# A change to a kernel

A Trainium2 kernel in raw Bass. Each change is traced through the code before it is run; then its result is given, and at the end why.

## The inputs

The reference program's inputs, by name, type and shape:

~~~text
x: float32 [16, 64, 512]
ctx_1024: float32 [16, 1601, 512]
mask_1x1xSxS2_ik0: int32 [1, 1, 64, 1601]
L0_xattn_w_q: float32 [512, 512]
L0_xattn_w_k: float32 [512, 512]
L0_xattn_w_v: float32 [512, 512]
L0_xattn_w_o: float32 [512, 512]
L0_attn_w_qkv: float32 [512, 1536]
L0_attn_b_qkv: float32 [1536]
L0_attn_a_q: float32 [32, 16]
L0_attn_b_q: float32 [16, 32]
L0_attn_a_v: float32 [32, 16]
L0_attn_b_v: float32 [16, 32]
L0_attn_w_proj: float32 [512, 512]
L0_attn_b_proj: float32 [512]
L0_ffn_wg1: float32 [512, 128]
L0_ffn_bg1: float32 [128]
L0_ffn_wg2: float32 [128, 40]
L0_ffn_bg2: float32 [40]
L0_ffn_We: float32 [20, 512, 512]
L0_ffn_be: float32 [20, 512]
~~~

## The kernel

This version passes the check below. Parts that the changes do not touch are left out, as marked.

~~~python
import concourse.bass as bass
from concourse import mybir
from contextlib import ExitStack
class Tally:
    def __init__(self, sem):
        self.sem, self.n = sem, 0
    def on(self, ins):
        self.n += 1
        ins.then_inc(self.sem, 1)
        return ins
def perceiver(nc, t, out):
    f32, f32r, i32, u32 = mybir.dt.float32, mybir.dt.float32r, mybir.dt.int32, mybir.dt.uint32
    ALU, ACT, AX = mybir.AluOpType, mybir.ActivationFunctionType, mybir.AxisListType
    NB, D, T, CW, PW, NC_, E, X8 = 16, 512, 1024, 416, 96, 4, 20, 15
    EPS = 1e-5
    SCALE = 32.0 ** -0.5
    R, X, EARLY, SPLIT, RW = 8, 6, 4, 9, D + 4
    LAST = E + X8
    root = ExitStack()
    with root:
        def sem(name):
            return root.enter_context(nc.semaphore(name))
        def sb(name, shape, dt=f32, es=root):
            return es.enter_context(nc.sbuf_tensor(name, shape, dt))
        banks = root.enter_context(nc.psum_tensor("bank", [128, 8, 512], f32))
        pb = [banks[:, i, :] for i in range(8)]
        scores, turned = banks[:, 4:8, 0:CW], banks[:, 4:8, CW:CW + 64]
        scores2, turned2 = banks[:, 4:8, 0:256].rearrange("p j (t k) -> p j t k", t=4), banks[:, 4:6, 256:512]
        cst = sb("cst", [128, 384])
        x_sb = sb("x_sb", [128, 8, D])
        stats = sb("stats", [128, 8, 6])
        mv = sb("mv", [128, 8, 2])
        rstd = sb("rstd", [128, 8])
        ident = cst[:, 0:128]
# ... lines 35 to 39 left out
        raw = sb("raw", [128, 2, 4, D])
        wh = [[sb(f"wh0{j}", [128, 4, D], f32r) for j in range(2)]]
        mbd = sb("mbd", [128, 2, 128])
# ... lines 43 to 69 left out
        xn = sb("xn", [128, 2, D], f32, first)
        first.close()
        second = ExitStack()
        pp = sb("pp", [128, 8 * D + PW], f32, second)
# ... lines 74 to 78 left out
        xu = [sb(f"xu{j}", [128, 4, T], f32r) for j in range(2)]
        wh.append([sb(f"wh1{j}", [128, 4, D], f32r) for j in range(2)])
        bro = sb("bro", [128, D + 4 * 4 + 40])
        g1 = [sb(f"g1{j}", [128, 4, 128], f32r) for j in range(2)]
        gw = sb("gw", [128, 24])
        nbias = sb("nbias", [128, 8])
        bproj, bcol, bg2 = bro[:, 0:D], bro[:, D:D + 16], bro[:, D + 16:D + 36]
        mid = ExitStack()
        kT = sb("kT", [128, 4, T], f32, mid)
        wh.append([sb(f"wh2{j}", [128, 4, D], f32r, mid) for j in range(2)])
        v2 = sb("v2", [128, 8, D], f32, mid)
# ... lines 90 to 98 stand in the diff
        be = sb("be", [E, D])
        hT = sb("hT", [128, T])
        pr = sb("pr", [128, 8, E])
# ... lines 102 to 108 left out
        sel = mbd[:, :, :].rearrange("p j n -> p (j n)")[:, 0:8 * E].rearrange("p (i e) -> p i e", e=E)
# ... lines 110 to 120 left out
        cs2 = sb("cs2", [128, 676])
        wr = sb("wr", [128, 6, 4, D])
        xi = sb("xi", [128, 6, RW])
# ... lines 124 to 130 stand in the diff
        xo = [xflat[1][:, j * 1024:(j + 1) * 1024].rearrange("p (h k n) -> p h k n", h=2, k=4) for j in range(2)]
        wraws = [raw[:, r] for r in range(2)] + [wr[:, r] for r in range(6)]
        wsplit = [[v[:, :, :] for v in wh[1]], [v[:, :, :] for v in wh[0]],
                  [xflat[0][:, j * 2048:(j + 1) * 2048].rearrange("p (k n) -> p k n", k=4) for j in range(2)]]
        upper, ones = cs2[:, 0:128], cs2[:, 128:256]
        tri, ks, e128, esh, jg = cs2[0:E, 256:296], cs2[0:E, 300:307], cs2[:, 320:340], cs2[:, 340:360], \
            cs2[0:1, 360:660]
        place_of = cs2[:, 660:676].bitcast(u32).rearrange("p (c i) -> p c i", c=2)
# ... lines 139 to 146 stand in the diff
        S = {n: sem(n) for n in names}
        d_we = [sem(f"d_we{i}") for i in range(R)]
        d_xi = [sem(f"d_xi{i}") for i in range(X)]
# ... lines 150 to 152 left out
        d_raw = (S["d_raw0"], S["d_raw1"])
# ... lines 154 to 159 left out
        def turn4(pe, bank, of, n=128):
# ... lines 161 to 163 left out
        def kview(bank):
            return bank[:, :].rearrange("p (k n) -> p k n", k=4)
# ... lines 166 to 178 left out
        uses = [("q", m) for m in range(4)] + [("k", g) for g in range(4)] + [("q", 4 + m) for m in range(4)]
# ... lines 180 to 203 left out
        def tensor(pe):
# ... lines 205 to 283 left out
            def spread(n):
                pe.wait_ge(S["v_o"], n)
                for p8 in range(8):
                    half, j = divmod(p8, 4)
# ... lines 288 to 371 left out
            def weight_lora(j, k):
# ... lines 373 to 375 left out
                last.then_inc(S["p_wl"], 1)
# ... lines 377 to 381 left out
            def project(i, w, bank):
                for k in range(4):
                    last = mm3(pe, bank[:, :], [v[:, k, i * 128:(i + 1) * 128] for v in xu],
                               [v[:, k, :] for v in w], k == 0, k == 3)
                return last
            def out_tile(i):
                if i % 2:
                    pe.wait_ge(S["g_h"], i // 2 - 1)
                else:
                    pe.wait_ge(S["v_h"], EARLY + i // 2 - 1)
                pe.wait_ge(*before("o", i))
                project(i, wh[0], pb[bank_of("o", i)]).then_inc(S["p_o"], 1)
            def turn_norm(i):
                pe.wait_ge(S["a_nx"], i + 1)
                if i >= 2:
                    pe.wait_ge(S["v_n2"], i - 1)
                elif i == 1:
                    pe.wait_ge(S["v_wl"], 1)
                turn4(pe, pb[3 + i % 2], lambda k: xall[:, i, k * 128:(k + 1) * 128]).then_inc(S["p_n"], 1)
            def queries2(hf, m):
                pe.wait_ge(S["v_n2"], 4 * hf + 4)
                pe.wait_ge(S["v_wl"], 4)
                pe.wait_ge(*before("qd", 4 * hf + m))
                feature_major(m, hf, wh[1], pb[bank_of("qd", 4 * hf + m)]).then_inc(S["p_qd"], 1)
            def keys2(hf, m):
                pe.wait_ge(S["v_w2"], 1)
                pe.wait_ge(*before("kT", 4 * hf + m))
                feature_major(m, hf, wh[2], pb[bank_of("kT", 4 * hf + m)]).then_inc(S["p_kT"], 1)
# ... lines 410 to 416 stand in the diff
                weight_lora(0, k)
            pe.wait_ge(S["s_bar"], BARRIER)
            out_tile(4)
            out_tile(5)
            turn_norm(0)
# ... lines 422 to 432 stand in the diff
            turn_norm(3)
            out_tile(7)
            for m in range(4):
                queries2(0, m)
# ... lines 437 to 460 stand in the diff
                            for j in range(4):
                                r, n, g = slice(32 * j, 32 * j + 32), 64 * (2 * i + b2), 2 * half + c
                                last = pe.matmul(scores2[64 * c:64 * c + 64, j, 2 * half + b2, :], q2[r, g, n:n + 64],
                                                 kT[r, g, n:n + 64], start=True, stop=True)
                last.then_inc(S["p_sc"], 1)
            def a_turn(i):
                for h in range(2):
                    pe.wait_ge(S["g_p2"], 2 * i + h + 1)
                    if i:
                        pe.wait_ge(S["a_t2"], 2 * i - 1 + h)
                    for j in range(4):
                        last = pe.transpose(pb[2 + h][:, j * 128:(j + 1) * 128],
                                            p2[i % 2][:, 4 * h + j].rearrange("p b k -> p (b k)"), ident)
# ... lines 474 to 501 stand in the diff
                    pe.wait_ge(S["a_nx"], 8 + i + 1)
                    pe.wait_ge(*before("n2", i))
                    turn4(pe, pb[bank_of("n2", i)], lambda k: xrow[:, i, k * 128:(k + 1) * 128]).then_inc(S["p_n2"], 1)
                else:
                    pe.wait_ge(S["v_g1"], 1)
                    pe.wait_ge(S["v_n2"], 8 + 4 * i + 4)
                    pe.wait_ge(*before("g1", i))
                    for k in range(4):
                        last = mm3(pe, pb[bank_of("g1", i)][:, :], [w[:, k, :] for w in g1],
                                   [v[:, k, i * 512:(i + 1) * 512] for v in xu], k == 0, k == 3)
                    last.then_inc(S["p_g1"], 1)
            for step in range(STEPS):
# ... lines 514 to 577 left out
            for j in range(X8):
                guards.append(pe.If(more > j))
                guards[-1].__enter__()
# ... lines 581 to 605 stand in the diff
            n = place.index(((what, i), bank[what, i]))
            for use, b in reversed(place[:n]):
                if b == bank[what, i]:
                    return read(*use)
            return S["s_bar"], BARRIER
        def last_of(b):
            return read(*[use for use, at in place if at == b][-1])
        def we_split(eng, n):
            eng.wait_ge(S["a_we"], n + 1)
            if n in (0, 2):
                eng.wait_ge(S["g_we"], n // 2 + 1)
            else:
                eng.wait_ge(S["v_we"], 1 if n == 1 else n - 1)
        def scalar(act):
            def copy(dst, src):
                return act.activation(dst, src, ACT.Copy)
            def weight_hi(dst, src, arrived):
                act.wait_ge(*arrived)
                copy(dst[0][:, :, :], src).then_inc(S["a_w"], 1)
            def turn_x(i):
# ... lines 626 to 628 left out
                copy(xt[0][:, :, (i % 4) * 128:(i % 4 + 1) * 128], kview(pb[5 + i % 2])).then_inc(S["a_xt"], 1)
            def context(n):
# ... lines 631 to 635 left out
                copy(chi[:, :, columns(n)], craw[:, :, :]).then_inc(S["a_ctx"], 1)
            def k_part(n, g):
# ... lines 638 to 640 left out
                copy(kk[:, g, :], at("k", 4 * n + g)[:, 0:CW]).then_inc(S["a_k"], 1)
            def queries(hf):
                for m in range(4):
                    act.wait_ge(S["p_q"], 4 * hf + m + 1)
                    copy(qc[:, m, hf * 512:(hf + 1) * 512], at("q", 4 * hf + m)[:, :]).then_inc(S["a_q"], 1)
# ... lines 646 to 648 left out
            def redo():
                act.drain().then_inc(S["s_redo"], 1)
                for i in range(EARLY):
                    act.wait_ge(S["s_redo"], REDONE + 4 * i)
                    early_hi(i).then_inc(S["s_redo"], 1)
            def cross(seg):
                for n in range(16 * seg, 16 * seg + NB + 1):
# ... lines 656 to 676 left out
                    def value(j):
# ... lines 678 to 684 left out
                        copy(vv[:, j % 4, :], at("v", j)[:, :]).then_inc(S["a_v"], 1)
                    for g in range(4):
                        if g % 2 == 0:
                            value(made(n) + g // 2)
                        for p8 in (2 * g, 2 * g + 1):
                            b = n - 16 * seg
                            bias = nmn[:, s, p8:p8 + 1] if seg else nm[:, b, p8:p8 + 1]
# ... lines 692 to 701 left out
                    if not seg and 0 <= n - SPLIT < EARLY:
                        act.wait_ge(S["v_o"], 2 * (n - SPLIT) + 2)
                        early_hi(n - SPLIT).then_inc(S["a_h"], 1)
# ... lines 705 to 722 left out
            for seg in range(1, NC_):
                guards.append(act.If(count > seg))
# ... lines 725 to 729 left out
                guards.pop().__exit__(None, None, None)
            act.drain().then_inc(S["s_bar"], 1)
# ... lines 732 to 740 stand in the diff
                act.activation(q2[:, m, hf * 512:(hf + 1) * 512], pb[bank_of("qd", 4 * hf + m)][:, :], ACT.Identity,
                               bias=bl[:, m:m + 1]).then_inc(S["a_qd"], 1)
            def keys2(hf, m):
                act.wait_ge(S["p_kT"], 4 * hf + m + 1)
                act.activation(kT[:, m, hf * 512:(hf + 1) * 512], pb[bank_of("kT", 4 * hf + m)][:, :], ACT.Identity,
                               bias=bcol[:, 4 + m:5 + m]).then_inc(S["a_kT"], 1)
            def first_hi(i):
                dst = xu[0][:, :, i * 128:(i + 1) * 128].rearrange("p c (b q) -> p c b q", b=2)
# ... lines 749 to 757 stand in the diff
                act.activation(dst, x_sb[:, i, :], ACT.Identity, bias=nbias[:, i:i + 1],
                               scale=rstd[:, i:i + 1]).then_inc(S["a_nx"], 1)
            def norm_hi(i):
                act.wait_ge(S["p_n"], i + 1)
                copy(xu[0][:, :, i * 128:(i + 1) * 128], kview(pb[3 + i % 2])).then_inc(S["a_n"], 1)
            for i in range(EARLY, 8):
# ... lines 764 to 766 left out
            norm(0, 0, xall[:, 0, :])
            norm(1, 1, xall[:, 1, :])
            weight_lora(0, 2)
# ... lines 770 to 775 stand in the diff
            norm(5, 5, xall[:, 5, :])
            norm_hi(2)
            norm_hi(3)
            norm(6, 6, xall[:, 6, :])
            norm(7, 7, xall[:, 7, :])
            queries2(0, 0)
# ... lines 782 to 803 stand in the diff
                    act.wait_ge(S["p_g1"], 2)
                else:
                    act.wait_ge(S["p_y"], n - 2)
                copy(wsplit[n % 3][0], wraws[n % R]).then_inc(S["a_we"] if n < E else S["a_wx"], 1)
            def gelu(hf):
                act.wait_ge(S["d_g1"], 32)
                act.wait_ge(S["p_g1"], hf + 1)
# ... lines 811 to 859 stand in the diff
            for h in range(2):
                act.wait_ge(S[f"d_s0{h}"], 64)
                copy(xrow[:, 4 * h:4 * h + 4, D:D + 1], mg[:, 4 * h:4 * h + 4, 1:2])
                act.activation(xrow[:, 4 * h:4 * h + 4, D + 1:D + 2].bitcast(u32),
                               place_of[:, 1, 4 * h:4 * h + 4].unsqueeze(2), ACT.Copy).then_inc(S["a_mk"], 1)
            def turn_tokens(n):
# ... lines 866 to 872 left out
                copy(xo[0][:, n % 2], kview(pb[5 + n % 2])).then_inc(S["a_xo"], 1)
            def block_of(n):
# ... lines 875 to 887 left out
                act.activation(yo[n % 4], pb[3 + n % 2][:, :], ACT.Identity,
                               scale=xi[:, n % X, D:D + 1]).then_inc(S["a_y"], 1)
# ... lines 890 to 900 left out
        def vector(dve):
            own = Tally(S["v_own"])
            def rest(dst, src, hi):
                return dve.tensor_tensor(dst, src, hi.bitcast(f32), ALU.subtract)
            def weight_lo(dst, src, n):
                dve.wait_ge(S["a_w"], n)
                rest(dst[1][:, :, :], src, dst[0][:, :, :]).then_inc(S["v_w"], 1)
# ... lines 908 to 911 left out
            def variance(i, n):
                dve.wait_ge(own.sem, own.n)
                dve.tensor_scalar(rstd[:, i:i + n], mv[:, i:i + n, 1], EPS, None, ALU.add).then_inc(S["v_var"], 1)
            def norm(i, dst):
                return dve.tensor_scalar(dst, x_sb[:, i, :], mv[:, i, 0:1], rstd[:, i:i + 1], ALU.subtract, ALU.mult)
# ... lines 917 to 953 left out
            def turn_x(i):
                dve.wait_ge(S["a_xt"], i + 1)
                pv, c = kview(pb[5 + i % 2]), slice((i % 4) * 128, (i % 4 + 1) * 128)
# ... lines 957 to 1020 left out
            def cross(seg):
# ... lines 1022 to 1024 left out
                for n in range(16 * seg, 16 * seg + NB + 1):
# ... lines 1026 to 1054 left out
                    for p8 in range(8):
# ... lines 1056 to 1070 left out
                        if p8 % 2 and seg:
                            c = slice(p8 - 1, p8 + 1)
                            dve.wait_ge(S["v_max"], 8 * n + p8 + 1)
                            dve.tensor_tensor(cor[:, s, c], nmn[:, s, c], nm[:, b, c],
                                              ALU.subtract).then_inc(S["v_cor"], 1)
# ... lines 1076 to 1104 left out
            for j in range(2):
                dve.tensor_tensor(mbd[:, j, :], mbd[:, j, :], ident, ALU.add).then_inc(S["v_lora"], 1)
# ... lines 1107 to 1129 left out
            def stat(i):
# ... lines 1131 to 1134 left out
                own.on(dve.tensor_scalar(rstd[:, i:i + 1], mv[:, i:i + 1, 1], EPS, None, ALU.add))
                dve.tensor_scalar(nbias[:, i:i + 1], mv[:, i:i + 1, 0], -1.0, None, ALU.mult).then_inc(S["v_r"], 1)
            def first_lo(i):
                dve.wait_ge(S["a_h"], i + 1)
                hi, lo = [v[:, :, i * 128:(i + 1) * 128].rearrange("p c (b q) -> p c b q", b=2) for v in xu]
# ... lines 1140 to 1146 stand in the diff
                dve.tensor_scalar(q2[:, m, hf * 512:(hf + 1) * 512], pb[bank_of("qd", 4 * hf + m)][:, :],
                                  bl[:, m:m + 1], None, ALU.add).then_inc(S["v_qd"], 1)
            def norm_lo(i):
                dve.wait_ge(S["a_n"], i + 1)
                c = slice(i * 128, (i + 1) * 128)
                rest(xu[1][:, :, c], kview(pb[3 + i % 2]), xu[0][:, :, c]).then_inc(S["v_n2"], 1)
# ... lines 1153 to 1162 stand in the diff
                dve.wait_ge(S["v_x1"], i + 1)
                stat(i)
# ... lines 1165 to 1174 left out
            out_add(4)
            out_add(5)
# ... lines 1177 to 1201 stand in the diff
                own.on(dve.tensor_reduce(mx2[:, s, :].rearrange("p (j t) -> p j t", j=4), scores2, AX.X, ALU.max))
                dve.wait_ge(own.sem, own.n)
                if i >= 2:
                    dve.wait_ge(S["p_t2"], 2 * (i - 2) + 2)
                mx = mx2[:, s, :].rearrange("p (j h b) -> p j h b", j=4, h=2)
                for h in range(2):
# ... lines 1208 to 1222 stand in the diff
                    own.on(dve.tensor_reduce(ls2[:, i % 3, :], p2[i % 2].rearrange("p t b k -> p (t b) k"), AX.X,
# ... lines 1224 to 1231 stand in the diff
                                      ALU.add).then_inc(S["v_x2"], 1)
                    dve.wait_ge(S["v_x2"], i + 1)
# ... lines 1234 to 1249 stand in the diff
            def we_lo(n):
                dve.wait_ge(S["a_we"] if n < E else S["a_wx"], n + 1 if n < E else n - E + 1)
                dve.tensor_tensor(wsplit[n % 3][1], wraws[n % R], wsplit[n % 3][0].bitcast(f32),
                                  ALU.subtract).then_inc(S["v_we"] if n < E else S["v_wx"], 1)
            we_lo(1)
            def chain(ins):
                own.on(ins)
# ... lines 1257 to 1260 left out
            chain(dve.tensor_tensor(pr[:, :, :], lg, bg2.unsqueeze(1).to_broadcast(wide), ALU.add))
            chain(dve.tensor_reduce(sg[:, :], pr[:, :, :], AX.X, ALU.max))
            dve.tensor_tensor(pr[:, :, :], pr[:, :, :], sg[:, :].unsqueeze(2).to_broadcast(wide),
                              ALU.subtract).then_inc(S["v_lg"], 1)
# ... lines 1265 to 1282 left out
            dve.tensor_tensor(sel[:, :, :], m12[:, 0, :, :], m12[:, 1, :, :], ALU.add).then_inc(S["v_sel"], 1)
            dve.wait_ge(S["v_sel"], 1)
            dve.tensor_reduce(pre[:, 8, :], sel[:, :, :].rearrange("p i e -> p e i"), AX.X,
                              ALU.add).then_inc(S["v_pre"], 1)
            dve.memset(pre[:, 0, :], 0.0)
            own.on(dve.tensor_copy(pre[:, 1, :], sel[:, 0, :]))
            for i in range(1, 7):
                dve.wait_ge(own.sem, own.n)
                ins = dve.tensor_tensor(pre[:, i + 1, :], pre[:, i, :], sel[:, i, :], ALU.add)
                if i < 6:
                    own.on(ins)
                else:
                    ins.then_inc(S["v_pre"], 1)
# ... lines 1296 to 1299 left out
            dve.tensor_scalar(orep[:, :], ones[0:E, :], sm[0:E, 9:10], None, ALU.mult).then_inc(S["v_orep"], 1)
# ... lines 1301 to 1322 left out
            dve.tensor_tensor(gt[:, :, :], gt[:, :, :], pr[:, :, :], ALU.mult).then_inc(S["v_gt"], 1)
# ... lines 1324 to 1355 left out
            for n, i in enumerate(BY_DVE):
                dve.wait_ge(d_ga[i], 16)
                for c in range(2):
                    if c:
                        dve.wait_ge(S["v_out"], 2 * n + 1)
                    dve.tensor_tensor(x_sb[:, i, :], x_sb[:, i, :], yga[:, i, c, :], ALU.add).then_inc(S["v_out"], 1)
        BY_DVE, BY_POOL = (0, 2, 3, 5, 7), (1, 4, 6)
        def gpsimd(pool):
# ... lines 1364 to 1374 left out
            def redo():
                pool.drain().then_inc(S["s_redo"], 1)
            def cross(seg):
                for n in range(16 * seg, 16 * seg + NB):
                    for p8 in range(8):
                        pool.wait_ge(S["v_rl"], 4 * n + p8 // 2 + 1)
                        pool.tensor_scalar(frame(p8), frame(p8), rl[:, n % 2, p8:p8 + 1], None,
                                           ALU.mult).then_inc(S["g_pn"], 1)
# ... lines 1383 to 1401 left out
            def first_lo(i):
                pool.wait_ge(S["a_h"], i + 1)
                hi, lo = [v[:, :, i * 128:(i + 1) * 128].rearrange("p c (b q) -> p c b q", b=2) for v in xu]
                pool.tensor_tensor(lo, acct[:, 2 * i:2 * i + 2, :].rearrange("p b (c q) -> p c b q", c=4),
                                   hi.bitcast(f32), ALU.subtract).then_inc(S["g_h"], 1)
            own = Tally(S["g_ln"])
            def factors(n, i):
                pool.wait_ge(S["v_r"], n + 1)
                alone(pool.tensor_tensor(rstd[:, i:i + 1], rstd[:, i:i + 1], cst[:, 140:141], ALU.pow))
                pool.tensor_tensor(nbias[:, i:i + 1], nbias[:, i:i + 1], rstd[:, i:i + 1],
                                   ALU.mult).then_inc(S["g_r"], 1)
            first_lo(5)
            factors(0, 0)
            factors(1, 1)
            first_lo(7)
            for i in range(2, 8):
                factors(i, i)
            pool.wait_ge(S["d_par"], 32)
            for i in range(8):
# ... lines 1421 to 1438 stand in the diff
                        ins = pool.tensor_tensor(wsplit[0][1][:, k, :], wraws[0][:, k, :],
                                                 wsplit[0][0][:, k, :].bitcast(f32), ALU.subtract)
                    if i == 7:
                        ins.then_inc(S["g_we"], 1)
            pool.wait_ge(S["a_we"], 3)
            pool.wait_ge(d_we[2], 16)
            pool.tensor_tensor(wsplit[2][1], wraws[2], wsplit[2][0].bitcast(f32), ALU.subtract).then_inc(S["g_we"], 1)
# ... lines 1446 to 1472 left out
            for n, i in enumerate(BY_POOL):
                pool.wait_ge(d_ga[i], 16)
                for c in range(2):
                    if c:
                        pool.wait_ge(S["g_out"], 2 * n + 1)
                    pool.tensor_tensor(x_sb[:, i, :], x_sb[:, i, :], yga[:, i, c, :], ALU.add).then_inc(S["g_out"], 1)
        cleared = [(7 * j, 7) for j in range(5)]
        Z_ALL = 16 * (4 * len(cleared) + 1)
        def sync(sp):
# ... lines 1482 to 1486 left out
            sp.dma_start(raw[:, 0], t["wq"]).then_inc(d_raw[0], 16)
            sp.dma_start(x_sb[:, 4:8, :], xv[4:8].rearrange("i p d -> p i d")).then_inc(d_x[1], 16)
            sp.dma_start(raw[:, 1], t["wk"]).then_inc(d_raw[1], 16)
# ... lines 1490 to 1507 left out
            def cross(seg, chunk):
                if seg == 1:
                    sp.wait_ge(S["p_o"], EARLY)
# ... lines 1511 to 1513 left out
                for b in range(NB - 1):
                    context(16 * seg + b + 1, b + 1, chunk)
                    if seg == 0 and b == 2:
                        sp.wait_ge(S["g_zero"], 1)
                        for first_, n_ in cleared:
                            for k in range(4):
                                sp.dma_start(t["xg"][first_ * 128:(first_ + n_) * 128,
                                                     k * 128:(k + 1) * 128].rearrange("(a p) n -> p a n", p=128),
                                             zero[:, :].unsqueeze(1).to_broadcast([128, n_, 128])).then_inc(
                                    S["d_z"], 16)
                        sp.dma_start(t["xg"][:, D:RW], t["empty"]).then_inc(S["d_z"], 16)
                    if seg == 0 and b == 4:
                        sp.wait_ge(S["v_w"], 3)
                        sp.dma_start(raw[:, 0], t["wo"]).then_inc(d_raw[0], 16)
                    if seg == 0 and b == 5:
                        sp.dma_start(raw[:, 1], t["w2q"]).then_inc(d_raw[1], 16)
                    if seg == 0 and b == 7:
                        sp.wait_ge(S["v_w"], 4)
                        sp.dma_start(raw[:, 0], t["w2k"]).then_inc(d_raw[0], 16)
# ... lines 1533 to 1536 left out
            sp.dma_start(raw[:, 0], t["wv"]).then_inc(d_raw[0], 16)
# ... lines 1538 to 1545 left out
            while guards:
                if len(guards) == 1:
                    sp.drain().then_inc(S["s_redo"], 1)
                    sp.wait_ge(S["s_redo"], BARRIER)
                    sp.dma_start(x_sb[:, 0:EARLY, :], xv[0:EARLY].rearrange("i p d -> p i d")).then_inc(S["s_redo"], 16)
# ... lines 1551 to 1555 left out
            sp.wait_ge(S["p_wl"], 4)
            sp.dma_start(raw[:, 1], t["w2v"]).then_inc(d_raw[1], 16)
            sp.wait_ge(S["v_w2"], 1)
            sp.dma_start(raw[:, 0], t["wproj"]).then_inc(d_raw[0], 16)
            def load_weight(n):
                if n >= LAST:
                    return
                r = n % R
# ... lines 1564 to 1572 stand in the diff
                    sp.dma_start(wraws[r], t["We"][n]).then_inc(d_we[r], 16)
                else:
                    expert = sp.value_load(ji[0:1, n - E:n - E + 1], min_val=0, max_val=E - 1)
                    sp.dma_start(wraws[r], t["We"][bass.ds(expert, 1)].rearrange(
                        "a p k n -> (a p) k n")).then_inc(d_we[r], 16)
            sp.wait_ge(S["p_n"], 8)
# ... lines 1579 to 1585 stand in the diff
                load_weight(n)
            load_weight(R + 1)
# ... lines 1588 to 1645 left out
def kernel(**inputs):
# ... lines 1647 to 1651 left out
    NC, CW, K = 4, 416, 1601
# ... lines 1653 to 1726 left out
~~~

## The check

Each version is built for the chip and then run in the instruction-level simulator with its race detector on. The run must end, and the outputs must be finite and agree with the reference within bounds. A version can fail by a data race, a semaphore race, a deadlock, NaN or inf, wrong values, a read of memory that it has not written, or a refusal by the build. The simulator fills memory that was never written with NaN and refuses most reads of bytes that still belong to an earlier tile. The race detector takes semaphore waits and drains, with what follows from them, as order. Queue order serves between TensorE's matmuls and transposes, except in the row-tile case below; on another engine it does not order a compute instruction's write after an earlier compute instruction's read, whatever the distance. It also counts as data races, when nothing orders them, two engines on one PSUM bank and 32-partition quadrant, reads included; two matmuls from different row tiles of one tiling mode into one bank and quadrant; and two Pool instructions in which different Q7 cores both read or both write the same 16 partitions, the cores being counted from each operand's start partition. A wait on an engine's compute instruction covers its earlier compute instructions. Most reads of SBUF or PSUM bytes last written under another tensor's name are refused, padding included.

## Change 1, to the kernel above

~~~diff
--- before.py
+++ after.py
@@ -90,9 +90,10 @@
         q2 = sb("q2", [128, 4, T], f32, mid)
         p2b = sb("p2b", [128, 8, 2, 64], f32, mid)
         pt2 = raw[:, 1].rearrange("p k n -> p (k n)").rearrange("p (s t q) -> p s t q", s=2, t=8)
-        bl = sb("bl", [128, 4], f32, mid)
+        bl = sb("bl", [128, 8], f32, mid)
         mx2 = sb("mx2", [128, 2, 16], f32, mid)
         ls2 = sb("ls2", [128, 3, 16], f32, mid)
+        wh.append([sb(f"wh3{j}", [128, 4, D], f32r, mid) for j in range(2)])
         mid.close()
         xm = sb("xm", [128, 2, D])
         hx = xm[:, :, :].rearrange("p j n -> p (j n)")
@@ -124,7 +125,7 @@
         xall = acc[:, 0:8 * D].rearrange("p (i n) -> p i n", i=8)
         xrow = acc[:, 0:8 * RW].rearrange("p (i n) -> p i n", i=8)
         p2 = [xall[:, 6:8, :].rearrange("p i n -> p (i n)").rearrange("p (t b k) -> p t b k", t=8, b=2), p2b[:, :, :, :]]
-        bvr, g1raw = xall[:, 4, :], xall[:, 5, :].rearrange("p (k n) -> p k n", k=4)
+        g1raw = xall[:, 5, :].rearrange("p (k n) -> p k n", k=4)
         yo = [xm[:, 0, :], xm[:, 1, :], hT[:, 0:D], hT[:, D:T]]
         yga = wr[:, 0:4].rearrange("p r (a c) n -> p (r a) c n", c=2)
         xflat = [v[:, :, :].rearrange("p k n -> p (k n)") for v in xu]
@@ -139,8 +140,8 @@
         names = """d_cst d_x0 d_x1 d_ctx d_cap d_z d_raw0 d_raw1 d_par
             v_own p_ids v_ids g_rstd v_mv v_var v_xn p_xt a_xt v_xt a_w v_w p_q a_q g_own g_zero
             a_ctx v_ctx p_k a_k v_k p_v a_v p_s v_max a_exp p_t a_pt v_pt p_pv v_o v_cap v_cor a_cor v_rl g_pn v_dg p_dg  v_lora s_bar
-            a_h v_h g_h p_o v_x1 s_redo v_r g_r g_ln a_nx p_n a_n v_n2 p_wl a_wl v_wl p_bl v_bl a_bv p_qd a_qd v_qd
-            p_kT a_kT p_v2 v_v2 a_w2 v_w2 g_we g_xb p_sc v_sm a_e2 v_rl2 g_p2 p_t2 a_t2 p_a2 a_h2 v_h2 p_pj v_x2 p_n2 a_n2
+            a_h v_h g_h p_o v_x1 s_redo v_r g_r g_ln a_nx p_n a_n v_n2 p_wl a_wl v_wl p_bl v_bl p_qd a_qd v_qd
+            p_kT a_kT p_v2 a_v2 a_w2 v_w2 g_we g_xb p_sc v_sm a_e2 v_rl2 g_p2 p_t2 a_t2 p_a2 a_h2 v_h2 p_pj v_x2 p_n2 a_n2
             d_g1 d_gate a_g1 v_g1 p_g1 a_gelu p_lg v_lg a_le v_sel v_pre p_cnt v_orep v_slot v_ji
             v_gt p_gT v_gT p_be v_y d_s00 d_s01 d_s1 a_mk g_out a_we v_we a_wx v_wx p_xo a_xo v_xo p_y a_y v_out d_out
             """.split()
@@ -410,7 +411,7 @@
             def values2(i):
                 pe.wait_ge(S["v_wl"], 8)
                 pe.wait_ge(*before("v2", i))
-                project(i, wh[1], pb[bank_of("v2", i)]).then_inc(S["p_v2"], 1)
+                project(i, wh[3], pb[bank_of("v2", i)]).then_inc(S["p_v2"], 1)
             pe.wait_ge(S["v_o"], NB)
             pe.wait_ge(d_raw[1], 32)
             for k in range(4):
@@ -422,11 +423,9 @@
             turn_norm(1)
             pe.wait_ge(S["d_par"], 32)
             pe.wait_ge(S["v_wl"], 4)
-            for c in range(4):
-                pe.matmul(pb[6][:, c:c + 1], mbd[:, 0, :], bcol[:, c:c + 1], start=True, stop=True)
-            for c in range(4):
-                last = pe.matmul(pb[7][:, c * 128:(c + 1) * 128], bcol[:, 8 + c:9 + c].to_broadcast([128, 128]),
-                                 mbd[:, 1, :], start=True, stop=True)
+            for c in range(8):
+                last = pe.matmul(pb[6][:, c:c + 1], mbd[:, c // 4, :], bcol[:, c + c // 4 * 4:c + c // 4 * 4 + 1],
+                                 start=True, stop=True)
             last.then_inc(S["p_bl"], 1)
             out_tile(6)
             turn_norm(2)
@@ -437,24 +436,20 @@
                 if m < 2:
                     turn_norm(4 + 2 * m)
                     turn_norm(5 + 2 * m)
-            for m in range(4):
-                queries2(1, m)
             pe.wait_ge(d_raw[1], 48)
             for m in range(4):
                 pe.wait_ge(*before("wl", 4 + m))
                 weight_lora(1, m)
                 keys2(0, m)
-            for i in range(4):
-                values2(i)
             def a_scores(i):
                 if i:
                     pe.wait_ge(S["v_sm"], 2 * i)
                 if i % 4 == 0:
-                    pe.wait_ge(S["a_qd"], 4)
-                    pe.wait_ge(S["v_qd"], 4)
+                    pe.wait_ge(S["a_qd"], 6 if i else 2)
+                    pe.wait_ge(S["v_qd"], 2)
                     pe.wait_ge(S["a_kT"], i + 4)
                 if i >= 3:
-                    pe.wait_ge(S["v_h2"], 2 * (i - 3) + 2)
+                    pe.wait_ge(S["v_h2"], i - 2)
                 for half in range(2):
                     for b2 in range(2):
                         for c in range(2):
@@ -474,28 +469,29 @@
                     last.then_inc(S["p_t2"], 1)
             def a_values(i):
                 pe.wait_ge(S["a_t2"], 2 * i + 2)
-                pe.wait_ge(S["v_v2"], i + 1)
+                pe.wait_ge(S["a_v2"], i + 1)
                 pe.wait_ge(S["v_sm"], 2 * min(i + 2, 7) + 2)
                 if i:
-                    pe.wait_ge(S["v_h2"], 2 * (i - 1) + 2)
+                    pe.wait_ge(S["v_h2"], i)
                 for g in range(4):
                     for j in range(4):
                         half, c = divmod(g, 2)
                         for b2 in range(2):
                             r = slice(64 * b2, 64 * b2 + 64)
-                            last = pe.matmul(turned2[32 * j:32 * j + 32, b2, 64 * g:64 * g + 64],
+                            last = pe.matmul(turned2[32 * j:32 * j + 32, g // 2, g % 2 * 128 + 64 * b2:g % 2 * 128 + 64 * b2 + 64],
                                              v2[r, i, 128 * g + 32 * j:128 * g + 32 * j + 32],
                                              pt2[r, i % 2, 4 * half + j, 64 * c:64 * c + 64], start=True, stop=True)
-                            if g == 3 and j == 3:
-                                last.then_inc(S["p_a2"], 1)
+                last.then_inc(S["p_a2"], 1)
             def dense(what, i):
-                if what == "kT":
+                if what == "qd":
+                    queries2(1, i - 4)
+                elif what == "kT":
                     keys2(1, i - 4)
                 elif what == "v2":
                     values2(i)
                 elif what == "pj":
                     pe.wait_ge(S["v_w2"], 2)
-                    pe.wait_ge(S["v_h2"], 2 * i + 2)
+                    pe.wait_ge(S["v_h2"], i + 1)
                     pe.wait_ge(*before("pj", i))
                     project(i, wh[0], pb[bank_of("pj", i)]).then_inc(S["p_pj"], 1)
                 elif what == "n2":
@@ -581,25 +577,27 @@
                 block_of(E + j)
             while guards:
                 guards.pop().__exit__(None, None, None)
-        beside = [([("kT", 4)], [("kT", 5)], []), ([("kT", 6)], [("kT", 7)], []),
-                  ([("v2", 4)], [("v2", 5)], []), ([("v2", 6)], [("pj", 0)], []),
-                  ([("v2", 7)], [("pj", 1)], [("n2", 0)]), ([("pj", 2)], [], [("n2", 1)]),
-                  ([("pj", 3)], [], [("n2", 2)]), ([("pj", 4)], [], [("n2", 3)]),
-                  ([("pj", 5)], [("g1", 0)], [("n2", 4)]), ([("pj", 6)], [], [("n2", 5)]),
-                  ([("pj", 7)], [], [("n2", 6)]), ([], [], [("n2", 7)]), ([], [], [("g1", 1)])]
+        beside = [([("qd", 4)], [("qd", 5)], [("qd", 6)]), ([("qd", 7)], [("kT", 4)], []),
+                  ([("kT", 5)], [("v2", 0)], [("kT", 6)]), ([("kT", 7)], [("v2", 1)], [("v2", 2)]),
+                  ([("v2", 3)], [("pj", 0)], []), ([("v2", 4)], [("pj", 1)], []),
+                  ([("v2", 5)], [("pj", 2)], [("n2", 0)]), ([("v2", 6)], [("pj", 3)], [("n2", 1)]),
+                  ([("v2", 7)], [("pj", 4)], [("n2", 2)]), ([("pj", 5)], [], [("n2", 3)]),
+                  ([("pj", 6)], [], [("n2", 4)]), ([("pj", 7)], [], [("g1", 0), ("n2", 5), ("n2", 6)]),
+                  ([], [], [("n2", 7)]), ([], [], [("g1", 1)])]
+        step_of = {use: step for step, parts in enumerate(beside) for part in parts for use in part}
         STEPS = len(beside)
-        ring = [("o", i) for i in range(EARLY, 8)] + [("qd", m) for m in range(8)]
-        ring += [use for m in range(4) for use in (("wl", 4 + m), ("kT", m))] + [("v2", i) for i in range(4)]
+        ring = [("o", i) for i in range(EARLY, 8)] + [("qd", m) for m in range(4)]
+        ring += [use for m in range(4) for use in (("wl", 4 + m), ("kT", m))]
         place = [(("wl", k), 4 + k) for k in range(4)] + [(use, n % 3) for n, use in enumerate(ring)]
         place += [(use, n % 2) for n, use in enumerate([use for step in beside for part in step for use in part])]
         bank = dict(place)
-        done = {"wl": ("v_wl", 0), "o": ("v_x1", 0), "kT": ("a_kT", 0), "v2": ("v_v2", 0),
+        done = {"wl": ("v_wl", 0), "o": ("v_x1", 0), "kT": ("a_kT", 0), "v2": ("a_v2", 0),
                 "pj": ("v_x2", 0), "n2": ("v_n2", 8), "g1": ("a_gelu", 0)}
         def bank_of(what, i):
             return bank[what, i]
         def read(what, i):
             if what == "qd":
-                return S["v_qd" if i % 2 else "a_qd"], i // 2 + 1
+                return (S["a_qd"], i - 1) if i >= 4 else (S["v_qd" if i % 2 else "a_qd"], i // 2 + 1)
             name, base = done[what]
             return S[name], base + i + 1
         def before(what, i):
@@ -732,9 +730,7 @@
             act.wait_ge(S["s_bar"], BARRIER)
             def weight_lora(j, k):
                 act.wait_ge(S["p_wl"], 4 * j + k + 1)
-                if j:
-                    act.wait_ge(S["p_qd"], 8)
-                copy(wh[1][0][:, k, :], pb[bank_of("wl", 4 * j + k)][:, :]).then_inc(S["a_wl"], 1)
+                copy(wh[1 + 2 * j][0][:, k, :], pb[bank_of("wl", 4 * j + k)][:, :]).then_inc(S["a_wl"], 1)
             def queries2(hf, m):
                 act.wait_ge(S["p_qd"], 4 * hf + m + 1)
                 act.wait_ge(S["v_bl"], 1)
@@ -749,9 +745,7 @@
                 copy(dst, acct[:, 2 * i:2 * i + 2, :].rearrange("p b (c q) -> p c b q", c=4)).then_inc(S["a_h"], 1)
             def norm(n, i, dst):
                 act.wait_ge(S["g_r"], n + 1)
-                if n == 11:
-                    act.wait_ge(S["v_v2"], 8)
-                elif n == 12:
+                if n == 12:
                     act.wait_ge(S["v_g1"], 1)
                 elif n >= 13:
                     act.wait_ge(S["p_t2"], 14)
@@ -770,6 +764,8 @@
             weight_lora(0, 3)
             norm(2, 2, xall[:, 2, :])
             norm(3, 3, xall[:, 3, :])
+            act.wait_ge(d_raw[0], 64)
+            copy(wh[2][0][:, :, :], raw[:, 0]).then_inc(S["a_w2"], 1)
             norm(4, 4, xall[:, 4, :])
             norm_hi(0)
             norm_hi(1)
@@ -782,22 +778,19 @@
             for i in range(4, 8):
                 norm_hi(i)
             queries2(0, 2)
-            act.wait_ge(S["p_n"], 5)
-            act.wait_ge(S["p_bl"], 1)
-            copy(bvr, pb[7][:, :]).then_inc(S["a_bv"], 1)
-            act.wait_ge(d_raw[0], 64)
-            copy(wh[2][0][:, :, :], raw[:, 0]).then_inc(S["a_w2"], 1)
-            for m in (0, 2):
-                queries2(1, m)
             for m in range(4):
+                if m == 2:
+                    act.wait_ge(d_raw[0], 80)
+                    copy(wh[0][0][:, :, :], raw[:, 0]).then_inc(S["a_w2"], 1)
                 weight_lora(1, m)
                 keys2(0, m)
-            act.wait_ge(d_raw[0], 80)
-            copy(wh[0][0][:, :, :], raw[:, 0]).then_inc(S["a_w2"], 1)
+            def values2(i):
+                act.wait_ge(S["p_v2"], i + 1)
+                copy(v2[:, i, :], pb[bank_of("v2", i)][:, :]).then_inc(S["a_v2"], 1)
             def we_hi(n):
                 act.wait_ge(d_we[n % R], 16 * (n // R + 1))
                 if n == 0:
-                    act.wait_ge(S["p_v2"], 8)
+                    act.wait_ge(S["p_qd"], 8)
                 elif n == 1:
                     act.wait_ge(S["p_pj"], 8)
                 elif n == 2:
@@ -811,49 +804,59 @@
                 act.wait_ge(S["p_sc"], 8)
                 act.activation(hx[:, hf * 512:(hf + 1) * 512], pb[bank_of("g1", hf)][:, :], ACT.Gelu,
                                bias=gw[:, 20:21]).then_inc(S["a_gelu"], 1)
+            def beside_read(uses):
+                for what, i in uses:
+                    if what == "qd":
+                        queries2(1, i - 4)
+                    elif what == "kT":
+                        keys2(1, i - 4)
+                    elif what == "v2":
+                        values2(i)
+                    elif what == "n2":
+                        act.wait_ge(S["p_n2"], i + 1)
+                        copy(xu[0][:, :, i * 128:(i + 1) * 128], kview(pb[bank_of("n2", i)])).then_inc(S["a_n2"], 1)
+                    elif what == "g1":
+                        gelu(i)
+            def norms(step):
+                for i in range(8):
+                    if step_of["pj", i] == step:
+                        norm(8 + i, i, xrow[:, i, 0:D])
             for step in range(STEPS):
-                if step < 2:
-                    keys2(1, 2 * step)
-                if 0 <= step - 4 < 8:
-                    norm(8 + step - 4, step - 4, xrow[:, step - 4, 0:D])
                 if step < 8:
                     i = step
                     pv = p2[i % 2].rearrange("p t b k -> p (t b k)")
                     act.wait_ge(S["v_sm"], 2 * i + 2)
                     act.activation(pv, pv, ACT.Exp, scale=SCALE).then_inc(S["a_e2"], 1)
+                beside_read(beside[step][0])
                 if 0 <= step - 1 < 8:
                     i = step - 1
                     for h in range(2):
                         act.wait_ge(S["p_t2"], 2 * i + h + 1)
                         if i >= 2:
-                            act.wait_ge(S["p_a2"], 2 * (i - 2) + 2)
+                            act.wait_ge(S["p_a2"], i - 1)
                         else:
                             act.wait_ge(S["p_wl"], 8)
                         copy(pt2[:, i % 2, 4 * h:4 * h + 4, :].rearrange("p a c -> p (a c)"),
                              pb[2 + h][:, :]).then_inc(S["a_t2"], 1)
-                if step < 2:
-                    keys2(1, 2 * step + 1)
+                norms(step - 1)
+                beside_read(beside[step][1])
                 if 0 <= step - 2 < 8:
                     i = step - 2
-                    for b2 in range(2):
-                        c = slice(i * 128 + 64 * b2, i * 128 + 64 * b2 + 64)
-                        act.wait_ge(S["p_a2"], 2 * i + b2 + 1)
-                        copy(xu[0][:, :, c],
-                             turned2[:, b2, :].rearrange("p (g q) -> p g q", g=4)).then_inc(S["a_h2"], 1)
-                if 0 <= step - 4 < 8:
-                    i = step - 4
-                    act.wait_ge(S["p_n2"], i + 1)
-                    copy(xu[0][:, :, i * 128:(i + 1) * 128], kview(pb[bank_of("n2", i)])).then_inc(S["a_n2"], 1)
+                    c = slice(i * 128, i * 128 + 128)
+                    act.wait_ge(S["p_a2"], i + 1)
+                    for g in range(4):
+                        ins = act.activation(xu[0][:, g, c], turned2[:, g // 2, g % 2 * 128:g % 2 * 128 + 128],
+                                             ACT.Identity, bias=bl[:, 4 + g:5 + g])
+                        if g % 2:
+                            ins.then_inc(S["a_h2"], 1)
+                beside_read(beside[step][2])
                 if step == 3:
                     act.wait_ge(S["d_g1"], 32)
                     copy(g1[0][:, :, :], g1raw).then_inc(S["a_g1"], 1)
                 if step == 5:
                     we_hi(0)
-                if step == 8:
-                    gelu(0)
-                if step == 11:
+                if step == 12:
                     we_hi(1)
-            gelu(1)
             act.wait_ge(S["v_lg"], 1)
             act.activation(pr[:, :, :], pr[:, :, :], ACT.Exp).then_inc(S["a_le"], 1)
             we_hi(2)
@@ -1140,7 +1143,8 @@
                 rest(lo, acct[:, 2 * i:2 * i + 2, :].rearrange("p b (c q) -> p c b q", c=4), hi).then_inc(S["v_h"], 1)
             def weight_lora(j, k):
                 dve.wait_ge(S["a_wl"], 4 * j + k + 1)
-                rest(wh[1][1][:, k, :], pb[bank_of("wl", 4 * j + k)][:, :], wh[1][0][:, k, :]).then_inc(S["v_wl"], 1)
+                w = wh[1 + 2 * j]
+                rest(w[1][:, k, :], pb[bank_of("wl", 4 * j + k)][:, :], w[0][:, k, :]).then_inc(S["v_wl"], 1)
             def queries2(hf, m):
                 dve.wait_ge(S["p_qd"], 4 * hf + m + 1)
                 dve.wait_ge(S["v_bl"], 1)
@@ -1153,10 +1157,6 @@
             def weight2(j, n):
                 dve.wait_ge(S["a_w2"], n)
                 rest(wh[j][1][:, :, :], raw[:, 0], wh[j][0][:, :, :]).then_inc(S["v_w2"], 1)
-            def values2(i):
-                dve.wait_ge(S["a_bv"], 1)
-                dve.wait_ge(S["p_v2"], i + 1)
-                dve.tensor_tensor(v2[:, i, :], pb[bank_of("v2", i)][:, :], bvr, ALU.add).then_inc(S["v_v2"], 1)
             def out_add(i):
                 dve.wait_ge(S["p_o"], i + 1)
                 dve.tensor_tensor(x_sb[:, i, :], x_sb[:, i, :], pb[bank_of("o", i)][:, :], ALU.add).then_inc(S["v_x1"], 1)
@@ -1177,25 +1177,22 @@
             norm_lo(0)
             norm_lo(1)
             dve.wait_ge(S["p_bl"], 1)
-            dve.tensor_copy(bl[:, :], pb[6][:, 0:4]).then_inc(S["v_bl"], 1)
+            dve.tensor_copy(bl[:, :], pb[6][:, 0:8]).then_inc(S["v_bl"], 1)
             out_add(6)
             norm_lo(2)
             norm_lo(3)
             out_add(7)
+            weight2(2, 1)
             norm_lo(4)
             norm_lo(5)
             queries2(0, 1)
             norm_lo(6)
             norm_lo(7)
             queries2(0, 3)
-            weight2(2, 1)
-            for m in (1, 3):
-                queries2(1, m)
             for k in range(4):
                 weight_lora(1, k)
-            for i in range(4):
-                values2(i)
-            weight2(0, 2)
+                if k == 2:
+                    weight2(0, 2)
             def a_softmax(i):
                 s = i % 2
                 dve.wait_ge(S["p_sc"], i + 1)
@@ -1208,15 +1205,16 @@
                     dve.tensor_tensor(p2[s][:, 4 * h:4 * h + 4, :, :], scores2[:, :, 2 * h:2 * h + 2, :],
                                       mx[:, :, h, :].unsqueeze(3).to_broadcast([128, 4, 2, 64]),
                                       ALU.subtract).then_inc(S["v_sm"], 1)
+            def norm2_lo(uses):
+                for what, i in uses:
+                    if what == "n2":
+                        c = slice(i * 128, (i + 1) * 128)
+                        dve.wait_ge(S["a_n2"], i + 1)
+                        rest(xu[1][:, :, c], kview(pb[bank_of("n2", i)]), xu[0][:, :, c]).then_inc(S["v_n2"], 1)
             for step in range(STEPS):
                 if step < 8:
-                    a_softmax(step)
-                for part in beside[step]:
-                    for what, i in part:
-                        if what == "v2":
-                            values2(i)
-                if step < 8:
                     i = step
+                    a_softmax(i)
                     dve.wait_ge(S["a_e2"], i + 1)
                     if i >= 3:
                         dve.wait_ge(S["g_p2"], 2 * (i - 3) + 2)
@@ -1224,8 +1222,9 @@
                                              ALU.add))
                     dve.wait_ge(own.sem, own.n)
                     dve.reciprocal(ls2[:, i % 3, :], ls2[:, i % 3, :]).then_inc(S["v_rl2"], 1)
-                if 0 <= step - 3 < 8:
-                    i = step - 3
+                for i in range(8):
+                    if step_of["pj", i] != step:
+                        continue
                     dve.wait_ge(S["g_xb"], i + 1)
                     dve.wait_ge(S["p_pj"], i + 1)
                     dve.tensor_tensor(x_sb[:, i, :], x_sb[:, i, :], pb[bank_of("pj", i)][:, :],
@@ -1234,16 +1233,14 @@
                     stat(i)
                 if 0 <= step - 2 < 8:
                     i = step - 2
-                    for b2 in range(2):
-                        c = slice(i * 128 + 64 * b2, i * 128 + 64 * b2 + 64)
-                        dve.wait_ge(S["a_h2"], 2 * i + b2 + 1)
-                        rest(xu[1][:, :, c], turned2[:, b2, :].rearrange("p (g q) -> p g q", g=4),
-                             xu[0][:, :, c]).then_inc(S["v_h2"], 1)
-                if 0 <= step - 4 < 8:
-                    i = step - 4
-                    c = slice(i * 128, (i + 1) * 128)
-                    dve.wait_ge(S["a_n2"], i + 1)
-                    rest(xu[1][:, :, c], kview(pb[bank_of("n2", i)]), xu[0][:, :, c]).then_inc(S["v_n2"], 1)
+                    c = slice(i * 128, i * 128 + 128)
+                    for g in range(4):
+                        dve.wait_ge(S["a_h2"], 2 * i + g // 2 + 1)
+                        ins = dve.scalar_tensor_tensor(
+                            out=xu[1][:, g, c], in0=turned2[:, g // 2, g % 2 * 128:g % 2 * 128 + 128],
+                            scalar=bl[:, 4 + g:5 + g], in1=xu[0][:, g, c].bitcast(f32), op0=ALU.add, op1=ALU.subtract)
+                    ins.then_inc(S["v_h2"], 1)
+                norm2_lo(beside[step][2])
                 if step == 3:
                     dve.wait_ge(S["a_g1"], 1)
                     rest(g1[1][:, :, :], g1raw, g1[0][:, :, :]).then_inc(S["v_g1"], 1)
@@ -1421,18 +1418,17 @@
                 pool.wait_ge(S["a_nx"], i + 1)
                 pool.tensor_tensor(x_sb[:, i, :], x_sb[:, i, :], bproj, ALU.add).then_inc(S["g_xb"], 1)
                 pool.wait_ge(S["g_xb"], i + 1)
-            for i in range(STEPS - 2):
-                if i >= 8:
-                    factors(8 + i - 3, i - 3)
-                    continue
-                pool.wait_ge(S["v_rl2"], i + 1)
-                for h in range(2):
-                    pv = p2[i % 2][:, 4 * h:4 * h + 4].rearrange("p t b k -> p (t b) k")
-                    pool.tensor_tensor(pv, pv, ls2[:, i % 3, 8 * h:8 * h + 8].unsqueeze(2).to_broadcast([128, 8, 64]),
-                                       ALU.mult).then_inc(S["g_p2"], 1)
-                if i >= 3:
-                    factors(8 + i - 3, i - 3)
-                if i >= 6:
+            for i in range(STEPS):
+                if i < 8:
+                    pool.wait_ge(S["v_rl2"], i + 1)
+                    for h in range(2):
+                        pv = p2[i % 2][:, 4 * h:4 * h + 4].rearrange("p t b k -> p (t b) k")
+                        pool.tensor_tensor(pv, pv, ls2[:, i % 3, 8 * h:8 * h + 8].unsqueeze(2).to_broadcast([128, 8, 64]),
+                                           ALU.mult).then_inc(S["g_p2"], 1)
+                for j in range(8):
+                    if step_of["pj", j] == i:
+                        factors(8 + j, j)
+                if i in (6, 7):
                     pool.wait_ge(S["a_we"], 1)
                     pool.wait_ge(d_we[0], 16)
                     for k in (2 * (i - 6), 2 * (i - 6) + 1):
@@ -1564,9 +1560,9 @@
                 if n == 0:
                     sp.wait_ge(S["v_w2"], 2)
                 elif n == 1:
-                    sp.wait_ge(S["p_a2"], 16)
+                    sp.wait_ge(S["p_a2"], 8)
                 elif n < R:
-                    sp.wait_ge(S["p_a2"], 16)
+                    sp.wait_ge(S["p_a2"], 8)
                 else:
                     we_split(sp, n - R) if n - R < E else sp.wait_ge(S["v_wx"], n - R - E + 1)
                 if n < E:
@@ -1579,7 +1575,7 @@
             sp.dma_start(g1raw, t["wg1"]).then_inc(S["d_g1"], 16)
             load_weight(0)
             load_weight(1)
-            sp.wait_ge(S["p_a2"], 16)
+            sp.wait_ge(S["p_a2"], 8)
             sp.dma_start(be[:, :], t["be"]).then_inc(S["d_gate"], 16)
             sp.dma_start(cs2[:, :], t["cs2"]).then_inc(S["d_gate"], 16)
             for n in range(2, R + 1):
~~~

### Trace

1. The hunks in order.
 - `bl` grows to [128, 8]. `wh[3]` is a new pair in `mid`, 16 KiB per partition.
 - `bvr` leaves `xall[:, 4]`. Semaphore `a_bv` goes and `v_v2` becomes `a_v2`.
 - `values2` on PE reads `wh[3]`.
 - The bias matmuls become eight columns of `pb[6]`.
 - The second half of the queries and values 0 to 3 move into `beside`. Score waits change.
 - `a_values` re-lays `turned2` and increments `p_a2` once per i.
 - `beside`, `ring`, `done` and `read` are rewritten, and `step_of` is new.
 - ACT gets new copy order, `values2`, `beside_read`, `norms`, and a biased read of `turned2`.
 - DVE loses `values2`, moves `weight2`, and takes a biased low part by `scalar_tensor_tensor`.
 - Pool places `factors` by `step_of`.
 - SP waits for `p_a2` 8 in place of 16.

2. Names. `a_v2` is declared, incremented by ACT `values2` and waited on in `a_values` and through `done`. The printed uses of `v_v2` and `a_bv` are all replaced or removed. This closes.

3. Does the bias still mean the same? The matmul for c=4 uses `mbd[:, 1, :]` and `bcol` column 4 + 4 = 8, and c=7 uses column 11. The result is a column over output features, stored in `bl[:, 4:8]`. Before, `bvr` put the same product along the free axis and added it to every row of `v2`. The weights in `p2` are multiplied by the reciprocal sum before the transpose, so each row sums to one and adding the bias after the weighted sum is equal. Partition 32j+x of group g is feature 128g+32j+x, which matches `bl[:, 4 + g]`. `copy(bl[:, :], pb[6][:, 0:8])` reads written columns. Values agree.

4. Is `wh[3]` filled before its first read? ACT copies `pb` into `wh[1 + 2 * j][0]` with j=1, DVE writes the low part and increments `v_wl` to 8, and PE `values2` waits for `v_wl` 8. The dropped wait `p_qd` 8 protected `wh[1]`, which is no longer overwritten there. Later `we_hi(0)` writes `wsplit[0]`, which is `wh[1]`, and waits for `p_qd` 8. This closes. The memory of `wh[3]` may be reused by `wr` or `xi`; the `wr` loads wait for `p_a2` 8, and PE issues v2 7 (step 8) and its increment ahead of `a_values(7)`, which depends on them through `a_v2` 8. The space total rests on left-out allocations and cannot be formed.

5. Query counts. For hf=0, ACT gives `a_qd` 2 and DVE `v_qd` 2. `a_scores(0)` waits for 2 and 2 and reads query columns below 512. For hf=1 all four are on ACT, so `a_qd` ends at 6, and `a_scores(4)` waits for 6. `read("qd", 4)` gives `a_qd` 3 and `read("qd", 7)` gives 6. These fit. `a_kT` 8 for i=4 needs ("kT", 7), in step 3, so it comes in time.

6. Can the new order deadlock? pj 0 in step 3 waits for `v_h2` 1, produced in the pipeline at step 2. pj 7 is in step 11, its norm is `norms(11)` at ACT step 12 ahead of part 1, and n2 7 is in part 2 of step 12. n2 6 in step 11 needs pj 6 from step 10, also ahead. g1 0 needs `v_n2` 12, that is n2 3 in step 9. On DVE `weight2(0, 2)` stands after `weight_lora(1, 2)`, while ACT copies `wh[0][0]` before its own `weight_lora(1, 2)`. No cycle appears in the printed lines.

7. `wh[0]` is overwritten by ACT at m == 2. By then ACT has waited for `p_wl` 6, and PE issued `out_tile(7)` before that matmul, so the reads are done. The raw slot is reloaded with `wproj` only after `v_w2` 1. This closes.

8. `a_values` and its PSUM. The write is `turned2[32 * j:32 * j + 32, g // 2, g % 2 * 128 + 64 * b2:...]`, with `r = slice(64 * b2, 64 * b2 + 64)` for both operands. `turned2` is `banks[:, 4:6, 256:512]`, so its index 0 is bank 4 and 1 is bank 5. First trips:
 - g=0, j=0, b2=0: rows 0-63, row tile 0, bank 4, partitions 0-31, columns 256-319.
 - g=0, j=0, b2=1: rows 64-127, row tile 64, bank 4, partitions 0-31, columns 320-383.
 A middle trip, g=2, j=1: both b2 write bank 5, partitions 32-63. The last, g=3, j=3: both write bank 5, partitions 96-127.

9. Does anything part the two row tiles? Before, the bank index was `b2`, so row tile 0 wrote only bank 4 and row tile 64 only bank 5. Now the pair has the same tile size (64 rows by 32 columns), the same bank and the same quadrant. They are adjacent TensorE instructions with no wait between them. The Trainium skill, "PSUM — Partial Sum Buffer", states that two TensorE writes from different row tiles of one tiling mode into one bank and quadrant raise the collision, and that disjoint columns do not help. The check says queue order does not serve across row tiles. So the pair is a data race on every schedule, first at i=0.

10. The remaining neighbours. `a_scores` uses `r` of 32j with bank 4 + j, so each row tile keeps its own bank. `a_values(i)` waits for `v_h2` i, which covers both readers of `turned2`: ACT increments `a_h2` at odd g, and DVE waits `2 * i + g // 2 + 1` before reading each bank. With g // 2 as the bank, ACT finishes bank 4 before DVE starts there. DVE takes one PSUM input, `in0`; `in1` is SBUF. Those are sound.

11. Weighing: the bias move, counts and ring hold on the printed lines, and the space cannot be totalled. The row-tile pair in `a_values` is certain and is met at the first block, well before any output is compared. The forecast is a data race of the PSUM bank kind.

Verdict before the run: it fails with a data race (chance of passing: 4 in 100).

### Result

The version failed with a data race.

~~~text
PsumBankConflict: PSUM bank conflict (core 0): PE WRITE(bank) and the earlier PE WRITE(bank) both use PSUM bank 4, partitions 0-31, and nothing orders them: the earlier instruction is PE instruction #3777 and engine PE is only synchronized with PE instructions through #3776. PSUM collision: two Tensor Engine matmuls from different row tiles (stationary operands at SBUF partitions 0 and 64, tiling mode 64x32) write the same PSUM bank quadrant (partitions 0-31 and 0-31) without ordering. The PE array runs different row tiles of one tiling mode concurrently; on trn2 this is NRT error 1004 (PSUM_COLLISION) at 4 or more fp32 columns per matmul and silently wrong sums at 1-2 columns.
Prior Instruction I-32947 :  PE Matmult wait:S[v_sm]>=6 out=[dt.float32@bank_set+2304:[[4096, 32], [1, 64]]] in=[dt.float32@raw_set+2048:[[4096, 64], [1, 64]], dt.float32@v2_set:[[4096, 64], [1, 32]]] start_tensor_calc=True stop_tensor_calc=True tile_size=(64, 32) tile_position=(0, 0) 
Current Instruction I-32948 :  PE Matmult out=[dt.float32@bank_set+2368:[[4096, 32], [1, 64]]] in=[dt.float32@raw_set+264192:[[4096, 64], [1, 64]], dt.float32@v2_set+262144:[[4096, 64], [1, 32]]] start_tensor_calc=True stop_tensor_calc=True tile_size=(64, 32) tile_position=(64, 0) 
~~~

## Trying a fix

Step 9 found this: #3776 and #3777 are its b2 = 0 and b2 = 1 pair, bank 4, partitions 0-31. The repair must index banks by b2 again; both readers then span two banks, so DVE must wait for all of ACT's reads.

~~~diff
--- before.py
+++ after.py
@@ -479,5 +479,5 @@
                         for b2 in range(2):
                             r = slice(64 * b2, 64 * b2 + 64)
-                            last = pe.matmul(turned2[32 * j:32 * j + 32, g // 2, g % 2 * 128 + 64 * b2:g % 2 * 128 + 64 * b2 + 64],
+                            last = pe.matmul(turned2[32 * j:32 * j + 32, b2, 64 * g:64 * g + 64],
                                              v2[r, i, 128 * g + 32 * j:128 * g + 32 * j + 32],
                                              pt2[r, i % 2, 4 * half + j, 64 * c:64 * c + 64], start=True, stop=True)
@@ -846,5 +846,6 @@
                     act.wait_ge(S["p_a2"], i + 1)
                     for g in range(4):
-                        ins = act.activation(xu[0][:, g, c], turned2[:, g // 2, g % 2 * 128:g % 2 * 128 + 128],
+                        ins = act.activation(xu[0][:, g, c].rearrange("p (b q) -> p b q", b=2),
+                                             turned2[:, :, 64 * g:64 * g + 64],
                                              ACT.Identity, bias=bl[:, 4 + g:5 + g])
                         if g % 2:
@@ -1236,8 +1237,9 @@
                     c = slice(i * 128, i * 128 + 128)
                     for g in range(4):
-                        dve.wait_ge(S["a_h2"], 2 * i + g // 2 + 1)
+                        dve.wait_ge(S["a_h2"], 2 * i + 2)
+                        hi, lo = [v[:, g, c].rearrange("p (b q) -> p b q", b=2) for v in xu]
                         ins = dve.scalar_tensor_tensor(
-                            out=xu[1][:, g, c], in0=turned2[:, g // 2, g % 2 * 128:g % 2 * 128 + 128],
-                            scalar=bl[:, 4 + g:5 + g], in1=xu[0][:, g, c].bitcast(f32), op0=ALU.add, op1=ALU.subtract)
+                            out=lo, in0=turned2[:, :, 64 * g:64 * g + 64],
+                            scalar=bl[:, 4 + g:5 + g], in1=hi.bitcast(f32), op0=ALU.add, op1=ALU.subtract)
                     ins.then_inc(S["v_h2"], 1)
                 norm2_lo(beside[step][2])
~~~

Row tile 0 writes only bank 4 and row tile 64 only bank 5, and DVE starts after ACT's second a_h2 increment, so neither bank is shared unordered. Counts and values stay. The risk is a second fault behind the first: bl is now read after p_a2 reaches 8, when SP may load wr, and whether their bytes overlap rests on left-out allocations. A pass is more likely than not. Chance of passing: 66 in 100.

The patched version failed with a data race.

~~~text
RaceCondition: Single-core race (core 0)
WRITE(wr) without proper synchronization with prior op READ(bl) which is DVE instruction #683, but this WRITE is only synchronized with DVE instructions through #676. The current op is SDMA packets on HWDGE queue of SP (qSPDynamicHW) engines 0,1,2,3,4,5,6,7,8,9,10,11,12,13,14,15 (#66 on engine 0).
Prior Instruction I-14573 : DVE TensorScalarPtr wait:S[a_h2]>=16 out=[dt.float32r@xu1_set+896:[[4096, 128], [1, 128]]] in=[dt.float32@bank_set+2304:[[4096, 128], [512, 2], [1, 64]], dt.float32@bl_set+4:[[8, 128], [1, 1]], dt.float32@xu0_set+896:[[4096, 128], [1, 128]]] op0=AluOpType.add reverse0=False op1=AluOpType.subtract reverse1=False apply_transpose=False is_tensor_scalar_addr=False is_scalar_tensor_tensor=True is_tensor_tensor_scan=False negate_second_output=False 
[cut]
~~~

### A second try, on top of the first

The bank conflict is gone, and another fault that it hid now shows. DVE #683 reads bl while computing xu1 columns from 896 = 7 * 128, so i = 7. An SP load writes wr over those bytes, synchronized with DVE only through #676; the rest is cut. bl lies in mid, which is closed before wr is allocated. In load_weight, n from 2 to R - 1 waits for p_a2 8, a_values(7) on PE. The change moved the value bias behind that point: ACT and then DVE read bl after a_values(7). The wait must cover both readers. v_h2 8 follows DVE's last read, which follows a_h2 16, ACT's reads and p_a2 8, so it replaces the wait. Load 1 fills raw, whose pt2 readers p_a2 8 covers.

~~~diff
--- before.py
+++ after.py
@@ -1565,5 +1565,5 @@
                     sp.wait_ge(S["p_a2"], 8)
                 elif n < R:
-                    sp.wait_ge(S["p_a2"], 8)
+                    sp.wait_ge(S["v_h2"], 8)
                 else:
                     we_split(sp, n - R) if n - R < E else sp.wait_ge(S["v_wx"], n - R - E + 1)
~~~

v_h2 reaches 8 only after the last reads of bl on ACT and DVE, so the loads into wr follow both. Those reads wait for no load after load 1, so no cycle arises on the printed lines, and no count or space changes. Left are other mid tiles under later writes and the unseen rest of the pipeline, which the run had not finished checking. Chance of passing: 82 in 100.

The patched version passed the check.

The run confirms that both reported faults are gone; the patched version was not run on a chip. The patch cures them. It gives up loads into `wr` overlapping the last `turned2` reads, and DVE's start after half of ACT's reads. Allocating `bl` outside `mid` could keep `p_a2` 8, if the space allows. Try 1 misnumbers "#3776 and #3777": the message makes #3777 the earlier matmul, while #3776 only ends the synchronized part. Its "must index banks by b2 again" is too strict: a wait that orders the two matmuls would also part them.

## Why change 1 failed

The deciding rule, that row tiles of one mode may not write one bank and quadrant unordered, stands in the check, the message and the Trainium skill's PSUM page.

The second rule: a write under a new tensor's name must follow every read of the older tensor in the same bytes. Before the change the printed reads of `bl` were those of the query copies, which the scores wait for, and the value bias was already in `v2`. So the old count of `p_a2` covered them; the change added later readers that it does not cover.

A chip would be harmed by the row tiles too: at 64 fp32 columns per matmul the PSUM page gives error 1004.

The trace in hindsight. Steps 8 and 9 decided the first fault; their bank, columns and tile size match the message.

Step 6 is false in "pj 0 in step 3": counted from 0, `("pj", 0)` is in `beside[4]`. Its conclusion survives, since `v_h2` 1 comes at step 2.

Step 10 does not follow `bl` to its new readers, and step 11 is false where it says that the bias move holds. The second run showed the overlap with `wr`. Step 4 had asked this question of `wh[3]`, but not of `bl`, which lies in the same `mid`.

The versions were built and reached the race detector, so the space total that step 4 could not form from the printed lines was not refused. The patched version passed, deadlock included, which bears out step 6's conclusion.

To carry over. When a PSUM output view is re-laid for matmuls whose operands start at different row partitions, list bank and quadrant for each row tile and check that no unordered pair of one tiling mode shares both. When a tensor in a reused region gains later readers, also compare them with the waits of the later writes into that region.
